# A change to a kernel

A Trainium2 kernel in Tile for eight cores. Each change is traced through the code before it is run; then its result is given, and at the end why.

## The inputs

From the reference program:

~~~python
kernel_name = 'mk_sandwich_d2_jaxref_r8_917bb6'
~~~

The reference program's inputs, by name, type and shape, before any split over the cores:

~~~text
L0_attn_x: bfloat16 [2, 1024, 256]
L0_attn_wq_codes: bfloat16 [256, 2048]
L0_attn_wq_scales: bfloat16 [8, 2048]
L0_attn_bq: bfloat16 [2048]
L0_attn_wk_codes: bfloat16 [256, 2048]
L0_attn_wk_scales: bfloat16 [8, 2048]
L0_attn_bk: bfloat16 [2048]
L0_attn_wv_codes: bfloat16 [256, 2048]
L0_attn_wv_scales: bfloat16 [8, 2048]
L0_attn_bv: bfloat16 [2048]
L0_attn_wo_codes: bfloat16 [2048, 256]
L0_attn_wo_scales: bfloat16 [64, 256]
L0_attn_bo: bfloat16 [256]
L0_ffn_gate_w: bfloat16 [704, 256]
L0_ffn_up_w: bfloat16 [704, 256]
L0_ffn_down_w: bfloat16 [256, 704]
L0_ffn_gate_s: bfloat16 [704]
L0_ffn_up_s: bfloat16 [704]
L0_ffn_down_s: bfloat16 [256]
L1_attn_w_attn: bfloat16 [256, 768]
L1_attn_b_attn: bfloat16 [768]
L1_attn_w_proj: bfloat16 [256, 256]
L1_attn_b_proj: bfloat16 [256]
L1_ffn_gate_w: bfloat16 [16, 256]
L1_ffn_Wg: bfloat16 [16, 256, 128]
L1_ffn_Wu: bfloat16 [16, 256, 128]
L1_ffn_Wd: bfloat16 [16, 128, 256]
L1_ffn_sWg: bfloat16 [256, 256]
L1_ffn_sWu: bfloat16 [256, 256]
L1_ffn_sWd: bfloat16 [256, 256]
~~~

## The kernel

This version passes the check below. Lines that stand in the diff are not repeated here, as marked.

~~~python
import math
from concourse import mybir
import concourse.bass as bass
AF = mybir.ActivationFunctionType
OP = mybir.AluOpType
BF = mybir.dt.bfloat16
F32 = mybir.dt.float32
I32 = mybir.dt.int32
ALL = ("core_a", "core_b", "hbm")
G8 = [list(range(8))]
EPS = 1e-5
def input_shard_spec():
    return {
        "L0_attn_wq_codes": (None, ALL), "L0_attn_wq_scales": (None, ALL), "L0_attn_bq": (ALL,),
        "L0_attn_wk_codes": (None, ALL), "L0_attn_wk_scales": (None, ALL), "L0_attn_bk": (ALL,),
        "L0_attn_wv_codes": (None, ALL), "L0_attn_wv_scales": (None, ALL), "L0_attn_bv": (ALL,),
    }
def kernel(tc, ins, outs):
    nc = tc.nc
    V, S, T, P, SY = nc.vector, nc.scalar, nc.tensor, nc.gpsimd, nc.sync
    x = ins["L0_attn_x"]
    out = outs[0]
    with tc.sbuf_pool(name="cst", bufs=1) as cst, tc.sbuf_pool(name="wk", bufs=2) as wk, \
            tc.sbuf_pool(name="sm", bufs=2) as sm, tc.psum_pool(name="ps", bufs=2) as ps:
        def psS(dt=F32, w=1024):
            return ps.tile([128, w], dt, name="psS", tag="S", bufs=2)
        def psA(shape, dt=F32):
            return ps.tile(shape, dt, name="psA", tag="A", bufs=2)
        def psM(shape, dt=F32):
            return ps.tile(shape, dt, name="psM", tag="M", bufs=2)
        identb = cst.tile([128, 128], BF, name="identb")
        identf = cst.tile([128, 128], F32, name="identf")
        maskb = cst.tile([128, 128], BF, name="maskb")
        onesr = cst.tile([1, 128], BF, name="onesr")
        nhalf = cst.tile([128, 8], F32, name="nhalf")
        P.memset(nhalf[:], -0.5)
        P.memset(identb[:], 0.0)
        P.affine_select(out=identb[:], in_=identb[:], compare_op=OP.not_equal, fill=1.0, base=0,
                        pattern=[[-1, 128]], channel_multiplier=1)
        V.tensor_copy(identf[:], identb[:])
        P.memset(onesr[:], 1.0)
        P.memset(maskb[:], 0.0)
# ... lines 43 to 67 stand in the diff
        gw = ins["L0_ffn_gate_w"]
        SY.dma_start_transpose(out=gT[:], in_=gw[:, :])
        SY.dma_start_transpose(out=uT[:], in_=ins["L0_ffn_up_w"][:, :])
        dw = ins["L0_ffn_down_w"]
        SY.dma_start_transpose(out=dT[:, 0:5, :], in_=dw[:, 0:640])
        SY.dma_start_transpose(out=dT[:, 5, :], in_=dw[:, 576:704])
        rgT = cst.tile([128, 2, 16], BF, name="rgT")
        SY.dma_start_transpose(out=rgT[:], in_=ins["L1_ffn_gate_w"][:, :])
        gsb = cst.tile([128, 704], BF, name="gsb")
        usb = cst.tile([128, 704], BF, name="usb")
        dsb = cst.tile([128, 256], BF, name="dsb")
        SY.dma_start(out=gsb[:], in_=ins["L0_ffn_gate_s"][:].partition_broadcast(128))
# ... lines 80 to 86 stand in the diff
                         in_=ins["L0_attn_wo_scales"][:, :].rearrange("(n r) f -> r n f", r=4)[r, :, :].unsqueeze(0).to_broadcast([32, 16, 256]))
        bor = cst.tile([1, 256], BF, name="bor")
        SY.dma_start(out=bor[:], in_=ins["L0_attn_bo"][:].unsqueeze(0))
        pid = SY.partition_id()
        xo = [cst.tile([128, 256], BF, name=f"xo{b}") for b in range(2)]
        for b in range(2):
            SY.dma_start(out=xo[b][:], in_=x[b, bass.ds(pid * 128, 128), :])
        wa = cst.tile([128, 2, 3, 32], BF, name="wa")
        wav = ins["L1_attn_w_attn"][:, :].rearrange("(n p) (t f) -> p n t f", p=128, t=3)
        for t in range(3):
            SY.dma_start(out=wa[:, :, t, :], in_=wav[:, :, t, bass.ds(pid * 32, 32)])
        bav = ins["L1_attn_b_attn"][:].rearrange("(t f) -> t f", t=3)
        ba = cst.tile([64, 2], BF, name="ba")
        P.memset(ba[:], 0.0)
        for t in range(2):
            for h in range(2):
                SY.dma_start(out=ba[32 * h:32 * h + 16, t:t + 1], in_=bav[t, bass.ds(pid * 32 + 16 * h, 16)].unsqueeze(1))
        bvl = cst.tile([128, 32], BF, name="bvl")
        SY.dma_start(out=bvl[:], in_=bav[2, bass.ds(pid * 32, 32)].partition_broadcast(128))
        wp = cst.tile([128, 2, 256], BF, name="wp")
        SY.dma_start(out=wp[:], in_=ins["L1_attn_w_proj"][:, :].rearrange("(n p) f -> p n f", p=128))
        bpr = cst.tile([1, 256], BF, name="bpr")
        SY.dma_start(out=bpr[:], in_=ins["L1_attn_b_proj"][:].unsqueeze(0))
        Wg = cst.tile([128, 18, 2, 128], BF, name="Wg")
        Wu = cst.tile([128, 18, 2, 128], BF, name="Wu")
        Wd = cst.tile([128, 18, 256], BF, name="Wd")
        for e0 in range(0, 16, 4):
            for (W, nm) in ((Wg, "Wg"), (Wu, "Wu")):
                for c in range(2):
                    SY.dma_start(out=W[:, e0:e0 + 4, c, :],
                                 in_=ins[f"L1_ffn_{nm}"][e0:e0 + 4, c * 128:c * 128 + 128, :].rearrange("e p i -> p e i"))
        for (W, nm) in ((Wg, "sWg"), (Wu, "sWu")):
            for c in range(2):
                SY.dma_start(out=W[:, 16:18, c, :],
# ... lines 121 to 146 stand in the diff
            ve = sm.tile([128, n], F32, name="ve", tag=f"ve{n}")
            V.tensor_scalar(ve[:], mv[:, :, 1], EPS, None, OP.add)
            rs = sm.tile([128, n], F32, name="rs", tag=f"rs{n}")
            P.tensor_tensor(rs[:], ve[:], nhalf[:, 0:n], OP.pow)
            return rs
        def ln_stats(src):
            st = sm.tile([128, 6], F32, name="st")
            V.bn_stats(st[:], src)
            mv = sm.tile([128, 1, 2], F32, name="mv")
            V.bn_aggr(mv[:, 0, :], st[:])
            return mv, rstd_of(mv, 1)
        def ln_apply(dst, src, mv, rs):
            V.tensor_scalar(dst, src, mv[:, 0, 0:1], rs[:, 0:1], OP.subtract, OP.mult)
        def a2a(dst, src, pat, stream, kind):
            with tc.collective(replica_groups=G8, shared_outs=[dst], sems=1, stream=stream) as cc:
# ... lines 162 to 264 stand in the diff
                pu = psM([128, 3, 128])
                for (pp, W) in ((pg, gT), (pu, uT)):
                    for i in range(3):
                        it = g3 * 3 + i
                        i0 = it * 128 if it < 5 else 576
                        for c in range(2):
                            T.matmul(pp[:, i, :], W[:, c, i0:i0 + 128], hT[:, c, :], start=c == 0, stop=c == 1)
                th = sm.tile([128, 3, 128], BF, name="th")
                S.activation(out=th[:], in_=pg[:], func=AF.Tanh, scale=0.5)
# ... lines 274 to 360 stand in the diff
            for c in range(2):
                T.transpose(pt[:, c, :], yv[:, c * 128:c * 128 + 128], identb[:])
            yT = sm.tile([128, 2, 128], BF, name="yT")
            V.tensor_copy(yT[:], pt[:])
            pa = psA([128, 256])
# ... lines 366 to 379 stand in the diff
            hT = sm.tile([128, 2, 128], BF, name="hTm")
# ... lines 381 to 386 stand in the diff
            sg = sm.tile([128, 16], F32, name="sg")
            S.activation(out=sg[:], in_=pr[:], func=AF.Tanh, scale=0.5)
            V.tensor_scalar(sg[:], sg[:], 1.0, 0.5, OP.add, OP.mult)
            m8 = sm.tile([128, 8], F32, name="m8")
            V.max(m8[:], sg[:])
            rp = sm.tile([128, 16], F32, name="rp")
            V.match_replace(rp[:], m8[:], sg[:], 0.0)
            ck = sm.tile([128, 16], F32, name="ck")
            V.tensor_tensor(ck[:], sg[:], rp[:], OP.subtract)
            den = sm.tile([128, 1], F32, name="den")
            V.tensor_reduce(den[:], m8[:], mybir.AxisListType.X, OP.add)
            V.tensor_scalar(den[:], den[:], 1e-6, None, OP.add)
            rd = sm.tile([128, 1], F32, name="rd")
            V.reciprocal(rd[:], den[:])
            cb = sm.tile([128, 16], F32, name="cb")
            V.tensor_scalar(cb[:], ck[:], rd[:, 0:1], 1.25, OP.mult, OP.mult)
            cB = sm.tile([128, 18, 128], BF, name="cB", bufs=1)
            V.memset(cB[:, 16:18, :], 0.5)
            pt = psM([16, 128])
            T.transpose(pt[:], cb[:], identf[:])
            cT = sm.tile([16, 128], BF, name="cT")
            V.tensor_copy(cT[:], pt[:])
            for e4 in range(4):
                pc = psM([128, 4, 128])
# ... lines 411 to 416 stand in the diff
                gu = psS()
                pg = gu[:, 0:n * 128].rearrange("p (e t) -> p e t", e=n)
                pu = gu[:, 512:512 + n * 128].rearrange("p (e t) -> p e t", e=n)
                for (pp, W) in ((pg, Wg), (pu, Wu)):
                    for i in range(n):
                        for c in range(2):
                            T.matmul(pp[:, i, :], W[:, e0 + i, c, :], hT[:, c, :], start=c == 0, stop=c == 1)
                th = sm.tile([128, 4, 128], BF, name="thm")
                S.activation(out=th[:, 0:n, :], in_=pg, func=AF.Tanh, scale=0.5)
                a = sm.tile([128, 4, 128], BF, name="am")
                V.scalar_tensor_tensor(a[:, 0:n, :], th[:, 0:n, :], 1.0, pg, OP.add, OP.mult)
# ... lines 428 to 433 stand in the diff
                T.matmul(pa[:], hh[:, e, :], Wd[:, e, :], start=j == 0, stop=j == 17)
            mv, rs = ln_stats(pa[:])
            t = sm.tile([128, 256], F32, name="t")
# ... lines 437 to 452 stand in the diff
~~~

## The check

Each version is built for the chip and then run in the instruction-level simulator with its race detector on. The run must end, and the outputs must be finite and agree with the reference within bounds. A version can fail by a data race, a semaphore race, a deadlock, NaN or inf, wrong values, a read of memory that it has not written, or a refusal by the build. The simulator fills memory that was never written with NaN and refuses most reads of bytes that still belong to an earlier tile. Tile gives a tile its slot at its first write; tiles of one tag take their slots in the order in which the code first writes them, while other ready work may be reordered; a deadlock over slots is found when the kernel is built.

## Change 1, to the kernel above

~~~diff
--- before.py
+++ after.py
@@ -43,25 +43,35 @@
         P.affine_select(out=maskb[:], in_=maskb[:], compare_op=OP.is_ge, fill=-1e30, base=0,
                         pattern=[[1, 128]], channel_multiplier=-1)
         xb = [cst.tile([128, 8, 256], BF, name=f"xb{b}") for b in range(2)]
-        for hf in range(2):
-            SY.dma_start(out=xb[0][:, hf * 4:hf * 4 + 4, :],
-                         in_=x[0, hf * 512:hf * 512 + 512, :].rearrange("(n p) c -> p n c", p=128))
+        for c4 in range(4):
+            SY.dma_start(out=xb[0][:, c4 * 2:c4 * 2 + 2, :],
+                         in_=x[0, c4 * 256:c4 * 256 + 256, :].rearrange("(n p) c -> p n c", p=128))
         wc, scl = {}, {}
-        for m in ("k", "q", "v"):
+        def load_w(m, e):
             wc[m] = cst.tile([128, 2, 256], BF, name=f"wc{m}")
             scl[m] = cst.tile([128, 2, 256], BF, name=f"scl{m}")
-            S.dma_start(out=wc[m][:], in_=ins[f"L0_attn_w{m}_codes"][:, :].rearrange("(n p) f -> p n f", p=128))
-            for c in range(2):
-                SY.dma_start(out=scl[m][:, c, :],
-                             in_=ins[f"L0_attn_w{m}_scales"][4 * c:4 * c + 4, :].unsqueeze(1).to_broadcast([4, 32, 256]))
+            e.dma_start(out=wc[m][:], in_=ins[f"L0_attn_w{m}_codes"][:, :].rearrange("(n p) f -> p n f", p=128))
+            for c in range(2):
+                e.dma_start(out=scl[m][:, c, :],
+                            in_=ins[f"L0_attn_w{m}_scales"][4 * c:4 * c + 4, :].unsqueeze(1).to_broadcast([4, 32, 256]))
+        load_w("k", S)
+        load_w("q", S)
         bqk = cst.tile([128, 2, 2], BF, name="bqk")
         SY.dma_start(out=bqk[:, 0, :], in_=ins["L0_attn_bq"][:].rearrange("(h d) -> d h", d=128))
         SY.dma_start(out=bqk[:, 1, :], in_=ins["L0_attn_bk"][:].rearrange("(h d) -> d h", d=128))
+        load_w("v", SY)
         bvb = cst.tile([128, 256], BF, name="bvb")
         SY.dma_start(out=bvb[:], in_=ins["L0_attn_bv"][:].partition_broadcast(128))
-        SY.dma_start(out=xb[1][:], in_=x[1, :, :].rearrange("(n p) c -> p n c", p=128))
+        for c4 in range(2):
+            SY.dma_start(out=xb[1][:, c4 * 4:c4 * 4 + 4, :],
+                         in_=x[1, c4 * 512:c4 * 512 + 512, :].rearrange("(n p) c -> p n c", p=128))
         bqkf = cst.tile([128, 2, 2], F32, name="bqkf")
-        V.tensor_copy(bqkf[:], bqk[:])
+        P.tensor_copy(bqkf[:], bqk[:])
+        warm = psM([128, 512])
+        wsrc = cst.tile([128, 512], BF, name="wsrc")
+        P.memset(wsrc[:], 0.0)
+        for _ in range(12):
+            T.matmul(warm[:], identb[:], wsrc[:], start=True, stop=True)
         gT = cst.tile([128, 2, 704], BF, name="gT")
         uT = cst.tile([128, 2, 704], BF, name="uT")
         dT = cst.tile([128, 6, 256], BF, name="dT")
@@ -80,7 +90,7 @@
         SY.dma_start(out=usb[:], in_=ins["L0_ffn_up_s"][:].partition_broadcast(128))
         SY.dma_start(out=dsb[:], in_=ins["L0_ffn_down_s"][:].partition_broadcast(128))
         woc = cst.tile([128, 16, 256], BF, name="woc")
-        wos = wk.tile([128, 16, 256], BF, name="wos", tag="Pt", bufs=4)
+        wos = wk.tile([128, 16, 256], BF, name="wos", tag="Pt", bufs=5)
         SY.dma_start(out=woc[:], in_=ins["L0_attn_wo_codes"][:, :].rearrange("(n p) f -> p n f", p=128))
         for r in range(4):
             SY.dma_start(out=wos[32 * r:32 * r + 32, :, :],
@@ -121,26 +131,29 @@
                              in_=ins[f"L1_ffn_{nm}"][c * 128:c * 128 + 128, :].rearrange("p (e i) -> p e i", e=2))
         SY.dma_start(out=Wd[:, 0:16, :], in_=ins["L1_ffn_Wd"][:, :, :].rearrange("e p f -> p e f"))
         SY.dma_start(out=Wd[:, 16:18, :], in_=ins["L1_ffn_sWd"][:, :].rearrange("(e p) f -> p e f", p=128))
-        w = {}
+        w = wc
         for m in ("k", "q", "v"):
-            w[m] = wc[m]
             V.tensor_tensor(w[m][:], wc[m][:], scl[m][:], OP.mult)
         wo = woc
-        P.tensor_tensor(wo[:], woc[:], wos[:], OP.mult)
-        for c in range(2):
-            P.tensor_tensor(gT[:, c, :], gT[:, c, :], gsb[:], OP.mult)
-            P.tensor_tensor(uT[:, c, :], uT[:, c, :], usb[:], OP.mult)
-        P.tensor_scalar(dsb[:], dsb[:], 0.5, None, OP.mult)
-        for i in range(6):
-            P.tensor_tensor(dT[:, i, :], dT[:, i, :], dsb[:], OP.mult)
         waq = cst.tile([128, 2, 2, 64], BF, name="waq")
-        P.memset(waq[:], 0.0)
-        for h in range(2):
-            P.tensor_copy(waq[:, :, :, 32 * h:32 * h + 16], wa[:, :, 0:2, 16 * h:16 * h + 16])
         baf = cst.tile([64, 2], F32, name="baf")
-        P.tensor_copy(baf[:], ba[:])
         rgTf = cst.tile([128, 2, 16], F32, name="rgTf")
-        P.tensor_copy(rgTf[:], rgT[:])
+        def prep_late():
+            for i in range(16):
+                P.tensor_tensor(wo[:, i, :], woc[:, i, :], wos[:, i, :], OP.mult)
+            for c in range(2):
+                for h in range(2):
+                    f = slice(352 * h, 352 * h + 352)
+                    P.tensor_tensor(gT[:, c, f], gT[:, c, f], gsb[:, f], OP.mult)
+                    P.tensor_tensor(uT[:, c, f], uT[:, c, f], usb[:, f], OP.mult)
+            P.tensor_scalar(dsb[:], dsb[:], 0.5, None, OP.mult)
+            for i in range(6):
+                P.tensor_tensor(dT[:, i, :], dT[:, i, :], dsb[:], OP.mult)
+            P.memset(waq[:], 0.0)
+            for h in range(2):
+                P.tensor_copy(waq[:, :, :, 32 * h:32 * h + 16], wa[:, :, 0:2, 16 * h:16 * h + 16])
+            P.tensor_copy(baf[:], ba[:])
+            P.tensor_copy(rgTf[:], rgT[:])
         rl0 = cst.tile([128, 2, 2, 8], F32, name="rl0")
         rl1 = cst.tile([128, 2, 8, 2], F32, name="rl1")
         def rstd_of(mv, n):
@@ -162,103 +175,136 @@
                 (recv,) = cc.sems
                 inc = cc.remote_dma_broadcast_einops(dst, src, remote_sem=recv, **{kind: pat})
                 cc.wait_inc(recv, inc, acquire=[dst])
-        qT, kT, vA = {}, {}, {}
-        def l0_qkv(b):
+        qT, kT, vA, xTs = {}, {}, {}, {}
+        def l0_ln(b):
             early = b == 0
             xn = xb[b]
             st = sm.tile([128, 8, 6], F32, name="st8", bufs=2)
             mv = sm.tile([128, 8, 2], F32, name="mv8", bufs=2)
+            nm = sm.tile([128, 8], F32, name="nm8", bufs=2)
+            xT = wk.tile([128, 2, 1024], BF, name="xT")
+            xTs[b] = xT
             for hf in range(2):
                 for i in range(hf * 4, hf * 4 + 4):
                     V.bn_stats(st[:, i, :], xb[b][:, i, :])
                     V.bn_aggr(mv[:, i, :], st[:, i, :])
                 rs = rstd_of(mv[:, hf * 4:hf * 4 + 4, :], 4)
+                if early:
+                    V.scalar_tensor_tensor(nm[:, hf * 4:hf * 4 + 4], mv[:, hf * 4:hf * 4 + 4, 0], -1.0, rs[:], OP.mult, OP.mult)
                 for i in range(4):
                     ii = hf * 4 + i
-                    V.tensor_scalar(xn[:, ii, :], xb[b][:, ii, :], mv[:, ii, 0:1], rs[:, i:i + 1], OP.subtract, OP.mult)
-            xT = wk.tile([128, 2, 1024], BF, name="xT")
-            for hf in range(2):
+                    if early and i % 2 == 0:
+                        S.activation(out=xn[:, ii, :], in_=xb[b][:, ii, :], func=AF.Identity,
+                                     scale=rs[:, i:i + 1], bias=nm[:, ii:ii + 1])
+                    else:
+                        V.tensor_scalar(xn[:, ii, :], xb[b][:, ii, :], mv[:, ii, 0:1], rs[:, i:i + 1], OP.subtract, OP.mult)
+                yield 0
                 pt = psM([128, 2, 512], BF)
                 for i in range(4):
                     for c in range(2):
                         T.transpose(pt[:, c, i * 128:i * 128 + 128], xn[:, hf * 4 + i, c * 128:c * 128 + 128], identb[:])
                 if early:
-                    S.copy(xT[:, :, hf * 512:hf * 512 + 512], pt[:])
+                    S.copy(xT[:, 0, hf * 512:hf * 512 + 512], pt[:, 0, :])
+                    V.tensor_copy(xT[:, 1, hf * 512:hf * 512 + 512], pt[:, 1, :])
                 else:
                     V.tensor_copy(xT[:, :, hf * 512:hf * 512 + 512], pt[:])
+                yield 460
             qT[b] = wk.tile([128, 2, 1024], BF, name="qT")
             kT[b] = wk.tile([128, 2, 1024], BF, name="kT")
             vA[b] = wk.tile([128, 8, 2, 130], BF, name="vA")
             P.memset(vA[b][:, :, :, 128:129], 1.0)
-            for h in range(2):
-                for (dst, m, j) in ((kT[b], "k", 1), (qT[b], "q", 0)):
-                    for hf in range(2):
-                        pm = psM([128, 512])
-                        for c in range(2):
-                            T.matmul(pm[:], w[m][:, c, h * 128:h * 128 + 128], xT[:, c, hf * 512:hf * 512 + 512],
-                                     start=c == 0, stop=c == 1)
-                        if early and m == "q":
-                            S.activation(out=dst[:, h, hf * 512:hf * 512 + 512], in_=pm[:], func=AF.Identity,
-                                         bias=bqkf[:, j, h:h + 1])
-                        else:
-                            V.tensor_scalar(dst[:, h, hf * 512:hf * 512 + 512], pm[:], bqkf[:, j, h:h + 1], None, OP.add)
+        def l0_qk(b, h, todo, act=()):
+            for (m, hf) in todo:
+                dst, j = (kT[b], 1) if m == "k" else (qT[b], 0)
+                pm = psM([128, 512])
+                for c in range(2):
+                    T.matmul(pm[:], w[m][:, c, h * 128:h * 128 + 128], xTs[b][:, c, hf * 512:hf * 512 + 512],
+                             start=c == 0, stop=c == 1)
+                if (m, hf) in act:
+                    S.activation(out=dst[:, h, hf * 512:hf * 512 + 512], in_=pm[:], func=AF.Identity,
+                                 bias=bqkf[:, j, h:h + 1])
+                else:
+                    V.tensor_scalar(dst[:, h, hf * 512:hf * 512 + 512], pm[:], bqkf[:, j, h:h + 1], None, OP.add)
+                yield 430
+        def l0_v(b):
             for i2 in range(4):
                 pm = psM([128, 2, 256])
                 for i in range(2):
                     for c in range(2):
-                        T.matmul(pm[:, i, :], xT[:, c, (i2 * 2 + i) * 128:(i2 * 2 + i) * 128 + 128], w["v"][:, c, :],
+                        T.matmul(pm[:, i, :], xTs[b][:, c, (i2 * 2 + i) * 128:(i2 * 2 + i) * 128 + 128], w["v"][:, c, :],
                                  start=c == 0, stop=c == 1)
                 for i in range(2):
                     V.tensor_tensor(vA[b][:, i2 * 2 + i, :, 0:128], pm[:, i, :].rearrange("p (h d) -> p h d", h=2),
                                     bvb[:].rearrange("p (h d) -> p h d", h=2), OP.add)
-        OT, OR = {}, {}
-        def l0_attn(b):
-            sc = 1.0 / math.sqrt(128.0)
-            OT[b] = wk.tile([128, 8, 2, 128], BF, name="OT", bufs=1)
-            for h in range(2):
-                Pt = [wk.tile([128, 4, 1024], BF, name="Pt", bufs=4) for _ in range(2)]
-                for kt in range(8):
-                    s = psS()
-                    for j in range(2):
-                        T.matmul(s[:, j * 512:j * 512 + 512], kT[b][:, h, kt * 128:kt * 128 + 128],
-                                 qT[b][:, h, j * 512:j * 512 + 512], start=True, stop=True)
-                    S.activation(out=Pt[kt // 4][:, kt % 4, :], in_=s[:], func=AF.Exp, scale=sc)
-                for (q0, n) in ((0, 3), (3, 3), (6, 2)):
-                    pa = psA([128, 3, 130])
-                    for i in range(n):
-                        for kt in range(8):
-                            T.matmul(pa[:, i, 0:129], Pt[kt // 4][:, kt % 4, (q0 + i) * 128:(q0 + i) * 128 + 128], vA[b][:, kt, h, 0:129],
-                                     start=kt == 0, stop=kt == 7)
-                    V.reciprocal(rl0[:, b, h, q0:q0 + n], pa[:, 0:n, 128])
-                    on = sm.tile([128, 3, 128], BF, name="on")
-                    V.tensor_tensor(on[:, 0:n, :], pa[:, 0:n, 0:128],
-                                    rl0[:, b, h, q0:q0 + n].unsqueeze(2).to_broadcast([128, n, 128]), OP.mult)
-                    pt = psM([128, 3, 128], BF)
-                    for i in range(n):
-                        T.transpose(pt[:, i, :], on[:, i, :], identb[:])
-                    V.tensor_copy(OT[b][:, q0:q0 + n, h, :], pt[:, 0:n, :])
-            OR[b] = wk.tile([128, 8, 256], BF, name="OR", tag="R8", bufs=4)
+                yield 430
+        OT, OR, Pts = {}, {}, {}
+        SC0 = 1.0 / math.sqrt(128.0)
+        def l0_s(b, h, j):
+            Pts[b, h, j] = wk.tile([128, 8, 512], BF, name="Pt", tag="Pt", bufs=5)
+            for kk in range(4):
+                s = psS()
+                for i in range(2):
+                    kt = kk * 2 + i
+                    T.matmul(s[:, i * 512:i * 512 + 512], kT[b][:, h, kt * 128:kt * 128 + 128],
+                             qT[b][:, h, j * 512:j * 512 + 512], start=True, stop=True)
+                S.activation(out=Pts[b, h, j][:, kk * 2:kk * 2 + 2, :].rearrange("p a q -> p (a q)"), in_=s[:], func=AF.Exp, scale=SC0)
+                yield 480
+        def l0_pv(b, h, j):
+            if (h, j) == (0, 0):
+                OT[b] = wk.tile([128, 8, 2, 128], BF, name="OT", bufs=1)
+            Pt = Pts[b, h, j]
+            for q2 in range(2):
+                pa = psA([128, 2, 130])
+                q0 = j * 4 + q2 * 2
+                for i in range(2):
+                    for kt in range(8):
+                        T.matmul(pa[:, i, 0:129], Pt[:, kt, (q2 * 2 + i) * 128:(q2 * 2 + i) * 128 + 128], vA[b][:, kt, h, 0:129],
+                                 start=kt == 0, stop=kt == 7)
+                    if i == 0:
+                        yield 450
+                V.reciprocal(rl0[:, b, h, q0:q0 + 2], pa[:, :, 128])
+                on = sm.tile([128, 2, 128], BF, name="on")
+                V.tensor_tensor(on[:], pa[:, :, 0:128],
+                                rl0[:, b, h, q0:q0 + 2].unsqueeze(2).to_broadcast([128, 2, 128]), OP.mult)
+                yield 450
+                pt = psM([128, 2, 128], BF)
+                for i in range(2):
+                    T.transpose(pt[:, i, :], on[:, i, :], identb[:])
+                V.tensor_copy(OT[b][:, q0:q0 + 2, h, :], pt[:])
+                yield 110
+        def l0_send(b):
+            OR[b] = wk.tile([128, 8, 256], BF, name="OR", tag="R8", bufs=3)
             a2a(OR[b][:], OT[b][:].rearrange("p s h t -> p s (h t)"), "R p S f -> S p R f", "o", "rearrange")
+            yield 0
         x2, hR = {}, {}
+        def res_ln(a, xin, dst, name):
+            mv, rs = ln_stats(a)
+            z = sm.tile([128, 256], F32, name="z")
+            V.scalar_tensor_tensor(z[:], a, rs[:, 0:1], xin, OP.mult, OP.add)
+            mv2, rs2 = ln_stats(z[:])
+            ln_apply(dst, z[:], mv2, rs2)
+            return z, mv, rs
+        def res_fix(xo_, z, mv, rs):
+            mr = sm.tile([128, 1], F32, name="mr")
+            V.tensor_tensor(mr[:], mv[:, 0, 0:1], rs[:, 0:1], OP.mult)
+            V.tensor_scalar(xo_, z[:], mr[:, 0:1], None, OP.subtract)
         def l0_post(b):
             pa = psA([128, 256])
             T.matmul(pa[:], onesr[:], bor[:], start=True, stop=False)
             for j in range(16):
                 T.matmul(pa[:], OR[b][:, j // 2, (j % 2) * 128:(j % 2) * 128 + 128], wo[:, j, :],
                          start=False, stop=j == 15)
-            mv, rs = ln_stats(pa[:])
-            t = sm.tile([128, 256], F32, name="t")
-            ln_apply(t[:], pa[:], mv, rs)
-            x1 = sm.tile([128, 256], F32, name="x1")
-            V.tensor_tensor(x1[:], t[:], xo[b][:], OP.add)
-            mv, rs = ln_stats(x1[:])
+                if j % 4 == 3:
+                    yield 430
             h = sm.tile([128, 256], BF, name="h")
-            ln_apply(h[:], x1[:], mv, rs)
+            z, mv, rs = res_ln(pa[:], xo[b][:], h[:], "z1")
             pt = psM([128, 2, 128], BF)
             for c in range(2):
                 T.transpose(pt[:, c, :], h[:, c * 128:c * 128 + 128], identb[:])
             hT = sm.tile([128, 2, 128], BF, name="hT")
             V.tensor_copy(hT[:], pt[:])
+            x1 = sm.tile([128, 256], F32, name="x1")
+            yield 110
             hh = sm.tile([128, 6, 128], BF, name="hh")
             for g3 in range(2):
                 pg = psM([128, 3, 128])
@@ -274,87 +320,85 @@
                 a = sm.tile([128, 3, 128], BF, name="a")
                 V.scalar_tensor_tensor(a[:], th[:], 1.0, pg[:], OP.add, OP.mult)
                 V.tensor_tensor(hh[:, g3 * 3:g3 * 3 + 3, :], pu[:], a[:], OP.mult)
+                yield 670
+            res_fix(x1[:], z, mv, rs)
             pa = psA([128, 256])
             for it in range(6):
                 lo = 0 if it < 5 else 64
                 T.matmul(pa[:], hh[lo:128, it, :], dT[lo:128, it, :], start=it == 0, stop=it == 5)
-            mv, rs = ln_stats(pa[:])
-            t = sm.tile([128, 256], F32, name="t")
-            ln_apply(t[:], pa[:], mv, rs)
-            x2[b] = wk.tile([128, 256], F32, name="x2")
-            V.tensor_tensor(x2[b][:], t[:], x1[:], OP.add)
-            mv, rs = ln_stats(x2[b][:])
+            yield 640
             h = sm.tile([128, 256], BF, name="h")
-            ln_apply(h[:], x2[b][:], mv, rs)
+            z, mv, rs = res_ln(pa[:], x1[:], h[:], "z2")
             pt = psM([128, 2, 128], BF)
             for c in range(2):
                 T.transpose(pt[:, c, :], h[:, c * 128:c * 128 + 128], identb[:])
             hT = sm.tile([128, 2, 128], BF, name="hTs")
             V.tensor_copy(hT[:], pt[:])
-            hR[b] = wk.tile([128, 8, 256], BF, name="hR", tag="R8", bufs=4)
+            x2[b] = wk.tile([128, 256], F32, name="x2")
+            hR[b] = wk.tile([128, 8, 256], BF, name="hR", tag="R8", bufs=3)
             a2a(hR[b][:], hT[:].rearrange("p c t -> p (c t)"), "R p f -> S p R f", "h", "repeat")
-        yR = {}
-        SEG = []
-        o = 0
-        for kt in range(8):
-            SEG.append(o)
-            o += 1024 - 128 * kt
-        NCOL = o
-        def l1_attn(b):
-            q = wk.tile([64, 1024], BF, name="q1", tag="qT")
-            k = wk.tile([64, 1024], BF, name="k1", tag="kT")
+            res_fix(x2[b][:], z, mv, rs)
+            yield 110
+        yR, q1, k1, v1, P1 = {}, {}, {}, {}, {}
+        def l1_qkv(b):
+            q = q1[b] = wk.tile([64, 1024], BF, name="q1", tag="qT")
+            k = k1[b] = wk.tile([64, 1024], BF, name="k1", tag="kT")
+            v = v1[b] = wk.tile([128, 8, 2, 18], BF, name="v1")
+            P.memset(v[:, :, :, 16:17], 1.0)
             hv = hR[b][:].rearrange("p r (c t) -> p r c t", c=2)
             for hf in range(2):
-                for (dst, j) in ((q, 0), (k, 1)):
+                for (dst, j) in ((k, 1), (q, 0)):
                     pm = psM([64, 512])
                     for c in range(2):
                         T.matmul(pm[:], waq[:, c, j, :], hv[:, hf * 4:hf * 4 + 4, c, :], start=c == 0, stop=c == 1)
                     V.tensor_scalar(dst[:, hf * 512:hf * 512 + 512], pm[:], baf[:, j:j + 1], None, OP.add)
-            v = wk.tile([128, 8, 2, 18], BF, name="v1")
-            P.memset(v[:, :, :, 16:17], 1.0)
-            pv = psM([128, 8, 32])
-            for r in range(8):
-                for c in range(2):
-                    T.matmul(pv[:, r, :], hv[:, r, c, :], wa[:, c, 2, :], start=c == 0, stop=c == 1)
-            for r in range(8):
-                V.tensor_tensor(v[:, r, :, 0:16], pv[:, r, :].rearrange("p (h d) -> p h d", h=2),
-                                bvl[:].rearrange("p (h d) -> p h d", h=2), OP.add)
-            Pl = [wk.tile([128, NCOL], BF, name=f"Pl{h}", tag="Pt", bufs=4) for h in range(2)]
-            for c0 in range(0, NCOL, 1024):
-                cw = min(1024, NCOL - c0)
-                ss = [psS() for _ in range(2)]
-                for kt in range(8):
-                    lo, hi = max(SEG[kt], c0), min(SEG[kt] + 1024 - 128 * kt, c0 + cw)
-                    while lo < hi:
-                        nx = min(hi, (lo // 512 + 1) * 512)
-                        diag = lo == SEG[kt]
-                        if diag:
-                            for h in range(2):
-                                T.matmul(ss[h][:, lo - c0:lo - c0 + 128], identb[:], maskb[:], start=True, stop=False)
-                        qlo = kt * 128 + lo - SEG[kt]
-                        cuts = [(lo, lo + 128, False), (lo + 128, nx, True)] if diag else [(lo, nx, True)]
-                        for (a0, a1, st) in cuts:
-                            if a0 >= a1:
-                                continue
-                            qq = kt * 128 + a0 - SEG[kt]
-                            for h in range(2):
-                                T.matmul(ss[h][:, a0 - c0:a1 - c0], k[32 * h:32 * h + 16, kt * 128:kt * 128 + 128],
-                                         q[32 * h:32 * h + 16, qq:qq + a1 - a0], start=st, stop=True,
-                                         tile_position=(32 * h, 0))
-                        lo = nx
+                    yield 430
+                pv = psM([128, 4, 32])
+                for r in range(4):
+                    for c in range(2):
+                        T.matmul(pv[:, r, :], hv[:, hf * 4 + r, c, :], wa[:, c, 2, :], start=c == 0, stop=c == 1)
+                V.tensor_tensor(v[:, hf * 4:hf * 4 + 4, :, 0:16], pv[:].rearrange("p r (h d) -> p r h d", h=2),
+                                bvl[:].rearrange("p (h d) -> p h d", h=2).unsqueeze(1).to_broadcast([128, 4, 2, 16]), OP.add)
+                yield 250
+        def l1_s(b, j):
+            P1[b, j] = [wk.tile([128, 4, 2, 512], BF, name="P1", tag="Pt", bufs=5) for _ in range(j + 1)]
+            for kt in range(4 * j + 4):
+                q0 = max(0, kt * 128 - j * 512)
+                wd = 512 - q0
+                diag = kt >= 4 * j
+                s = psS()
                 for h in range(2):
-                    S.activation(out=Pl[h][:, c0:c0 + cw], in_=ss[h][:, 0:cw], func=AF.Exp, scale=0.25)
-            pa = psA([128, 8, 2, 18])
-            for qt in range(8):
+                    if diag:
+                        T.matmul(s[:, h * 512:h * 512 + 128], identb[:], maskb[:], start=True, stop=False)
+                cuts = [(0, 128, False), (128, wd, True)] if diag else [(0, wd, True)]
+                for (a0, a1, st) in cuts:
+                    if a0 < a1:
+                        for h in range(2):
+                            T.matmul(s[:, h * 512 + a0:h * 512 + a1], k1[b][32 * h:32 * h + 16, kt * 128:kt * 128 + 128],
+                                     q1[b][32 * h:32 * h + 16, j * 512 + q0 + a0:j * 512 + q0 + a1], start=st, stop=True,
+                                     tile_position=(32 * h, 0))
+                S.activation(out=P1[b, j][kt // 4][:, kt % 4, :, q0:512], in_=s[:].rearrange("p (h q) -> p h q", h=2)[:, :, 0:wd],
+                             func=AF.Exp, scale=0.25)
+                yield 480
+        yS = {}
+        def l1_pv(b, j):
+            if j == 0:
+                yS[b] = wk.tile([128, 8, 2, 16], BF, name="y")
+            pa = psA([128, 4, 2, 18])
+            for q in range(4):
+                qt = 4 * j + q
                 for h in range(2):
                     for kt in range(qt + 1):
-                        o = SEG[kt] + (qt - kt) * 128
-                        T.matmul(pa[:, qt, h, 0:17], Pl[h][:, o:o + 128], v[:, kt, h, 0:17], start=kt == 0, stop=kt == qt)
-            V.reciprocal(rl1[:, b, :, :], pa[:, :, :, 16])
-            y = wk.tile([128, 8, 2, 16], BF, name="y")
-            V.tensor_tensor(y[:], pa[:, :, :, 0:16], rl1[:, b, :, :].unsqueeze(3).to_broadcast([128, 8, 2, 16]), OP.mult)
-            yR[b] = wk.tile([128, 8, 32], BF, name="yR")
-            a2a(yR[b][:], y[:].rearrange("p s h d -> p s (h d)"), "R p S f -> S p R f", "y", "rearrange")
+                        T.matmul(pa[:, q, h, 0:17], P1[b, j][kt // 4][:, kt % 4, h, q * 128:q * 128 + 128], v1[b][:, kt, h, 0:17],
+                                 start=kt == 0, stop=kt == qt)
+                yield 60 * (qt + 1)
+            V.reciprocal(rl1[:, b, 4 * j:4 * j + 4, :], pa[:, :, :, 16])
+            V.tensor_tensor(yS[b][:, 4 * j:4 * j + 4, :, :], pa[:, :, :, 0:16],
+                            rl1[:, b, 4 * j:4 * j + 4, :].unsqueeze(3).to_broadcast([128, 4, 2, 16]), OP.mult)
+            if j == 1:
+                yR[b] = wk.tile([128, 8, 32], BF, name="yR")
+                a2a(yR[b][:], yS[b][:].rearrange("p s h d -> p s (h d)"), "R p S f -> S p R f", "y", "rearrange")
+            yield 0
         def l1_post(b):
             pt = psM([128, 2, 128], BF)
             yv = yR[b][:].rearrange("p r f -> p (r f)")
@@ -366,14 +410,10 @@
             T.matmul(pa[:], onesr[:], bpr[:], start=True, stop=False)
             for c in range(2):
                 T.matmul(pa[:], yT[:, c, :], wp[:, c, :], start=False, stop=c == 1)
-            mv, rs = ln_stats(pa[:])
-            t = sm.tile([128, 256], F32, name="t")
-            ln_apply(t[:], pa[:], mv, rs)
             x3 = sm.tile([128, 256], F32, name="x3")
-            V.tensor_tensor(x3[:], t[:], x2[b][:], OP.add)
-            mv, rs = ln_stats(x3[:])
-            h = sm.tile([128, 256], F32, name="hf")
-            ln_apply(h[:], x3[:], mv, rs)
+            h = sm.tile([128, 256], F32, name="hf", bufs=1)
+            z, mv, rs = res_ln(pa[:], x2[b][:], h[:], "z3")
+            yield 220
             pt = psM([128, 2, 128])
             for c in range(2):
                 T.transpose(pt[:, c, :], h[:, c * 128:c * 128 + 128], identf[:])
@@ -381,6 +421,8 @@
             V.tensor_copy(hT[:], pt[:])
             hTf = sm.tile([128, 2, 128], F32, name="hTf")
             S.copy(hTf[:], pt[:])
+            res_fix(x3[:], z, mv, rs)
+            yield 500
             pr = psM([128, 16])
             for c in range(2):
                 T.matmul(pr[:], hTf[:, c, :], rgTf[:, c, :], start=c == 0, stop=c == 1)
@@ -411,6 +453,7 @@
                 for i in range(4):
                     T.matmul(pc[:, i, :], identb[0:16, e4 * 4 + i:e4 * 4 + i + 1].to_broadcast([16, 128]), cT[:], start=True, stop=True)
                 S.copy(cB[:, e4 * 4:e4 * 4 + 4, :], pc[:])
+                yield 230
             hh = sm.tile([128, 18, 128], BF, name="hm", bufs=2)
             for e0 in (16, 0, 4, 8, 12):
                 n = 2 if e0 == 16 else 4
@@ -428,6 +471,7 @@
                 a2 = sm.tile([128, 4, 128], BF, name="a2")
                 V.tensor_tensor(a2[:, 0:n, :], pu, a[:, 0:n, :], OP.mult)
                 V.tensor_tensor(hh[:, e0:e0 + n, :], a2[:, 0:n, :], cB[:, e0:e0 + n, :], OP.mult)
+                yield 900
             pa = psA([128, 256])
             order = [16, 17] + list(range(16))
             for j, e in enumerate(order):
@@ -437,16 +481,58 @@
             ln_apply(t[:], pa[:], mv, rs)
             xf = wk.tile([128, 256], BF, name="xf")
             V.tensor_tensor(xf[:], t[:], x3[:], OP.add)
-            xR = wk.tile([128, 8, 256], BF, name="xR", tag="R8", bufs=4)
+            xR = wk.tile([128, 8, 256], BF, name="xR", tag="R8", bufs=3)
             a2a(xR[:], xf[:], "R p f -> S p R f", "x", "repeat")
             SY.dma_start(out=out[b, :, :].rearrange("(r p) f -> p r f", p=128), in_=xR[:])
-        l0_qkv(0)
-        l0_attn(0)
-        l0_post(0)
-        l0_qkv(1)
-        l0_attn(1)
-        l0_post(1)
-        l1_attn(0)
-        l1_attn(1)
-        l1_post(0)
-        l1_post(1)
+        from collections import deque
+        fill = deque()
+        def drain():
+            while fill:
+                for _ in fill.popleft():
+                    pass
+        def run(main, slack=480):
+            budget = 0
+            for _ in main:
+                budget += slack
+                while fill and budget > 0:
+                    try:
+                        budget -= next(fill[0])
+                    except StopIteration:
+                        fill.popleft()
+        KQ = [("k", 0), ("q", 0), ("k", 1), ("q", 1)]
+        for _ in l0_ln(0):
+            pass
+        for _ in l0_qk(0, 0, KQ[0:3], act=(("q", 0),)):
+            pass
+        fill.extend([l0_qk(0, 0, KQ[3:]), l0_v(0)])
+        run(l0_s(0, 0, 0))
+        prep_late()
+        fill.extend([l0_pv(0, 0, 0), l0_qk(0, 1, KQ)])
+        run(l0_s(0, 0, 1))
+        fill.extend([l0_ln(1), l0_pv(0, 0, 1)])
+        run(l0_s(0, 1, 0))
+        fill.extend([l0_qk(1, 0, KQ), l0_pv(0, 1, 0)])
+        run(l0_s(0, 1, 1))
+        drain()
+        fill.extend([l0_pv(0, 1, 1), l0_send(0), l0_v(1)])
+        run(l0_s(1, 0, 0))
+        fill.extend([l0_qk(1, 1, KQ), l0_pv(1, 0, 0)])
+        run(l0_s(1, 0, 1))
+        fill.extend([l0_pv(1, 0, 1), l0_post(0)])
+        run(l0_s(1, 1, 0))
+        fill.extend([l0_pv(1, 1, 0)])
+        run(l0_s(1, 1, 1))
+        fill.extend([l0_pv(1, 1, 1), l0_send(1), l1_qkv(0)])
+        drain()
+        run(l1_s(0, 0))
+        fill.extend([l1_pv(0, 0), l0_post(1)])
+        run(l1_s(0, 1))
+        drain()
+        fill.extend([l1_pv(0, 1), l1_qkv(1)])
+        drain()
+        run(l1_s(1, 0))
+        fill.extend([l1_pv(1, 0), l1_post(0)])
+        run(l1_s(1, 1))
+        drain()
+        fill.extend([l1_pv(1, 1), l1_post(1)])
+        drain()
~~~

### Trace

1. The hunks, in the order of the diff.
 - Loads: `xb[0]` arrives in four DMAs and `xb[1]` in two. `load_w` puts k and q on ScalarE's queue and v on SP's. `bqkf` is copied by GpSimd. Twelve `warm` matmuls go into one M slot.
 - `wos`: tag Pt goes from 4 to 5 buffers.
 - Preparation: `w = wc`; the GpSimd dequantisation moves into `prep_late()`.
 - Layer 0: `l0_qkv` and `l0_attn` become the generators `l0_ln`, `l0_qk`, `l0_v`, `l0_s`, `l0_pv`, `l0_send`. Pt tiles become [128, 8, 512]; R8 goes from 4 to 3.
 - Residuals: `res_ln` and `res_fix` replace the explicit normalise-and-add.
 - Layer 1: `l1_attn` becomes `l1_qkv`, `l1_s`, `l1_pv`, with P1 tiles [128, 4, 2, 512] in tag Pt.
 - `l1_post`: yields are added, `hf` has one buffer, and `res_ln` is used.
 - Driver: a deque `fill`, with `run(main, slack=480)` and `drain()`, interleaves the generators.

2. Loads. `x[0, c4 * 256:c4 * 256 + 256, :]` fills tiles 2·c4 and 2·c4+1: 0-1 for c4=0, 6-7 for c4=3, so all eight are written. For `xb[1]`, c4=0 gives 0-3 and c4=1 gives 4-7. Each scale DMA writes `scl[m][:, c, :]` from 4×32 = 128 source rows, a whole partition set. Both `wc` and `scl` are written before `V.tensor_tensor(w[m][:], wc[m][:], scl[m][:], OP.mult)`. The load hunk closes.

3. Warm-up matmuls. `wsrc` is set by `P.memset(wsrc[:], 0.0)` and `identb` is built above, so neither operand is unwritten. `warm` is 512 fp32, which is 2 KiB and one bank, and the Trainium skill limits one matmul output to one bank. Each matmul starts afresh. The tile has no reader, and the following M tile can take the other slot. `P.tensor_copy(bqkf[:], bqk[:])` is SBUF to SBUF, legal for GpSimd.

4. PSUM over the interleaving. S takes two slots of 4 KiB, four banks; A takes two and M takes two; the total is eight. Could a main generator and a fill generator hold the same tag out of turn? `l0_s` and `l1_s` take only `psS()`. Only `fill[0]` advances, so fill generators run one after another, and `pa` held across a yield belongs to one generator alone. `l1_post` takes S tiles, but its last entry runs under `drain()` with no main. This closes by the FIFO in `next(fill[0])`.

5. Pt slots. `wos` is the first tile, then Pts (0,0,0), (0,0,1), (0,1,0), (0,1,1): five slots. The sixth, (1,0,0), needs one of these five to be released; `prep_late()` has the last read of `wos`, traced earlier. Each tile is 8 × 512 × 2 = 8192 bytes, as is `wos`; 5 × 8192 = 40960 against the earlier 4 × 9216 = 36864 for the largest former Pt tile, while R8 gives back 4096. The sum is unchanged for these two tags.

6. Driver, first run. Before it, `l0_qk(0, 0, KQ[0:3])` writes k half 0, q half 0, k half 1 for h=0. `run(l0_s(0, 0, 0))` reads all of k and q columns 0-511 at h=0, all written. Fill is qk(0,0,[("q",1)]) and v(0). `l0_s` yields four times, kk=0 to 3. Trip 1: budget 480, q costs 430 and leaves 50; that generator ends and is popped; v costs 430 and leaves -380. Trips 2 to 4 take one v step each: -330, -280, -230. All four V steps are done, and q half 1 is written.

7. Driver, second run. The question is whether `l0_qk(0, 1, KQ)` runs within it. Fill is the spent v(0), pv(0,0,0), qk(0,1). `l0_pv` yields 450, 450, 110 for each q2.
 - Trip 1: budget 480; v(0) is popped; 450 leaves 30; 450 leaves -420.
 - Trip 2: 60; 110 leaves -50.
 - Trip 3: 430; 450 leaves -20.
 - Trip 4: 460; 450 leaves 10; 110 leaves -100.
 The main has no fifth yield, so the loop ends. The pv generator has given its last yield but is still at the head; qk(0,1) has not started.

8. Third run. Next come `fill.extend([l0_ln(1), l0_pv(0, 0, 1)])` and `run(l0_s(0, 1, 0))`, with no `drain()` between. In `for _ in main:` the main advances to its first yield before the `while fill` loop is entered. That first step traces `kT[b][:, h, kt * 128:kt * 128 + 128]` and `qT[b][:, h, j * 512:j * 512 + 512]` with b=0, h=1, kt=0 and 1. The writers of `dst[:, h, ...]` for h=1 are only in `l0_qk(0, 1, KQ)`, still waiting second in the deque.

9. Could another line have written those bytes? kT[0] and qT[0] are written nowhere but in `l0_qk`, and the only earlier calls have h=0. The tiles have slots from their h=0 writes, so the h=1 half of each row holds no data. Tile takes dependencies from program order, so the later writes become write-after-read and cannot move ahead. A deficit in the third run makes it no better: after trip 1 (480), the spent pv is popped, k half 0 costs 430 and q half 0 costs 430, leaving -380. Only then does q half 0 exist, after kk=0 has already read it. Trip 2 reads k columns 256-511, now written; trip 3 reads k columns 512-767, whose k half 1 step ran in trip 2 (budget 100). The kk=0 read stays wrong on every schedule.

10. Remaining places. R8 with three slots sees OR, hR and xR in turn, each read by later consumers already queued. In `res_ln`, z = a·rs + x differs from the full sum by the per-row constant mean·rs, which the next normalisation removes and `res_fix` subtracts. In P1, columns below q0 are unwritten on diagonal tiles, yet `l1_pv` reads kt ≤ qt only, so its q·128 columns start at or above q0. These close.

11. Weighing. Steps 7 to 9 give a certain read of the h=1 halves of kT[0] and qT[0] before any write, with the budget arithmetic fixed at trace time. No build refusal or slot cycle was found ahead of it. Since unwritten memory holds NaN, a NaN report is the neighbouring possibility, but the fault itself is a read of memory never written. The forecast is a failure of that kind, at the first scores of batch 0, head 1.

Verdict before the run: it reads memory that it has not written, or goes out of bounds (chance of passing: 4 in 100).

### Result

The version read memory that it had not written, or went out of bounds.

~~~text
concourse.bass_interp.WorkerFailure: Worker process crashed during simulation: 1 (exit code 1), 2 (exit code 1), 3 (exit code 1), 4 (exit code 1), 5 (exit code 1), 6 (exit code 1), 7 (exit code 1), 8 (exit code 1)
Worker 1 raised RuntimeError: Attempt to read data for sbuf tensor kT_307 (id: 57) accessed memory that's uninitialized
(The other workers' errors are in this exception's `raised`, and on stderr.)
~~~

## Trying a fix

Steps 7 to 9: `kT_307` fits kT[0], whose h=1 half `run(l0_s(0, 1, 0))` reads first. The slip recurs: `run(l0_s(1, 0, 1))` ends with only k half 0 of `l0_qk(1, 1, KQ)` traced, so `l0_s(1, 1, 0)` reads unwritten q. Both need the queue emptied first.

~~~diff
--- before.py
+++ after.py
@@ -510,4 +510,5 @@
         fill.extend([l0_pv(0, 0, 0), l0_qk(0, 1, KQ)])
         run(l0_s(0, 0, 1))
+        drain()
         fill.extend([l0_ln(1), l0_pv(0, 0, 1)])
         run(l0_s(0, 1, 0))
@@ -519,4 +520,5 @@
         fill.extend([l0_qk(1, 1, KQ), l0_pv(1, 0, 0)])
         run(l0_s(1, 0, 1))
+        drain()
         fill.extend([l0_pv(1, 0, 1), l0_post(0)])
         run(l0_s(1, 1, 0))
~~~

Each `drain()` finishes the head-1 projections before their first scores; recounting the budgets of every later run finds each remaining operand written before its reader. No tile or byte is added. Pt still has five slots with earlier readers traced, and R8 is written as OR, hR, OR, hR, xR, xR, each predecessor consumed. A pass is expected; the remaining risk is a race or a collective fault later than the first crash. Chance of passing: 87 in 100.

The patched version passed the check.

The pass confirms both forecast drains together; neither was tested alone, and the patched version was not run on a chip. The patch cures the reads. "Both need the queue emptied first" asks too much: no `l0_s` run needs more than its own `l0_qk` finished. The first `drain()` finds nothing else unfinished. The second also finishes `l0_pv(1, 0, 0)`, giving up its interleaving with `run(l0_s(1, 1, 0))`. No further place shows the slip.

## Why change 1 failed

In `run`, main reaches its first yield before fill is fed, so every operand of that step must have its writer traced beforehand. The rule comes from program order, from which Tile takes dependencies. Before the change, `l0_qkv(b)` finished before `l0_attn(b)`. A chip would take leftover bytes as keys and queries, so the scores would be wrong there too (not run).

The trace in hindsight. The forecast was right. Steps 7 to 9 decided it, and their budgets hold on a recount, as do those of step 6.

Step 4 is false in "This closes by the FIFO in `next(fill[0])`": `l1_post(0)` is queued beside `run(l1_s(1, 1))`, and eight trips of 480 carry it to `gu = psS()`, so main and fill share tag S. What closes it is that each S tile is read before its generator yields; the patched version keeps this sharing.

Step 10 is false in "each read by later consumers already queued": `l0_send(0)` writes OR[0] during `run(l0_s(1, 0, 1))`, and its reader `l0_post(0)` is queued only after that run. What closes R8 is that the readers of each tile are traced before the tile that takes its slot.

The second site, `run(l0_s(1, 1, 0))`, was missed by the trace. No step rested on a left-out line. The result settles step 11's doubt: the simulator reported the unwritten read, not NaN.

To carry over. When straight-line code becomes generators interleaved by a budget, count the trips for each consumer and confirm, for each of its steps and from the first on, that the writer of every operand the step reads has been traced, not merely queued.
